# A change to a kernel

A Trainium2 kernel in raw Bass. Each change is traced through the code before it is run; then its result is given, and at the end why.

## The inputs

From the reference program:

~~~python
kernel_name = 'mk_gnn_ffn_d1_gnn_r8_c886e1'
~~~

The reference program's inputs, by name, type and shape:

~~~text
x: float32 [12500, 256]
src: int32 [200000]
dst: int32 [200000]
L0_gnn_W: float32 [256, 256]
L0_gnn_a_l: float32 [1, 4, 64]
L0_gnn_a_r: float32 [1, 4, 64]
L0_ffn_gamma: float32 [256]
L0_ffn_beta: float32 [256]
L0_ffn_Wr: float32 [256, 8]
L0_ffn_br: float32 [8]
L0_ffn_W1: float32 [8, 256, 512]
L0_ffn_b1: float32 [8, 512]
L0_ffn_W2: float32 [8, 512, 256]
L0_ffn_b2: float32 [8, 256]
~~~

## The kernel

This version passes the check below. Parts that the changes do not touch are left out, as marked.

~~~python
from contextlib import ExitStack
import concourse.bass as bass
from concourse import mybir
ALU = mybir.AluOpType
ACT = mybir.ActivationFunctionType
AX = mybir.AxisListType
F32, BF16, I32, U32, I16 = (mybir.dt.float32, mybir.dt.bfloat16, mybir.dt.int32, mybir.dt.uint32,
                            mybir.dt.int16)
P = 128
N, E, D = 12500, 200000, 256
HEADS, FEAT = 4, 64
HF1 = FEAT + 1
SUMS = HEADS * HF1
NT = -(-N // P)
LAST = N - (NT - 1) * P
GT = 4
GE = GT * P
NG = (E + NT * (GE - 1)) // GE
TT = NG * GT
CHUNK = 16
CFULL, REM = E // P, E % P
C = -(-E // (P * CHUNK)) * CHUNK
BLOCKS = [416, 384, 384, 384]
UB = 7
NPIECE = 3 * HEADS
ROW = D + HEADS + NPIECE // 2
BIG = float(2.0 ** 99)
SLOPE, EPS, TINY = 0.2, 1e-5, 1e-16
EXPERTS, HID = 8, 512
JUNK = (C - CFULL) * P
NO_LANE = 255
XPARTS = [0, 25, 50, 74, NT - 1]
assert sum(BLOCKS) == C and NT % UB == 0 and NG % 4 == 0 and all(b % (2 * CHUNK) == 0 for b in BLOCKS)
def gnn_moe(nc, x, src, dst, W, a_l, a_r, gamma, beta, Wr, br, W1, b1, W2, b2, out):
    hrows = nc.dram_tensor("hrows", [NT * P, ROW], F32, kind="Internal").ap()
    table = nc.dram_tensor("table", [P * TT + JUNK, 2], I32, kind="Internal").ap()
    table_lanes = table[0:P * TT, :].rearrange("(p t) w -> p (t w)", p=P)
    with ExitStack() as ctx:
        def sb(name, shape, dt=F32):
            return ctx.enter_context(nc.sbuf_tensor(name, shape, dt))
        def sem(name):
            return ctx.enter_context(nc.semaphore(name))
        class Region:
            def __init__(self, name, words):
                self.t, self.words, self.at = sb(name, [P, words]), words, 0
            def carve(self, cols, dt=F32, lanes=P):
                words = cols if dt != BF16 else -(-cols // 2)
                v = self.t[0:lanes, self.at:self.at + words]
                self.at += words
                assert self.at <= self.words, (self.at, self.words)
                return v if dt == F32 else v.bitcast(dt)
# ... lines 52 to 58 left out
        before = sb("before", [P, P])
        ones = sb("ones", [P, P])
        head_sel = sb("head_sel", [NPIECE, HEADS * P], BF16)
        big_ident = sb("big_ident", [P, P], BF16)
        ident_bf = sb("ident_bf", [P, P], BF16)
        eps_c = sb("eps_c", [P, 1])
        acc = sb("acc", [P, (NT + 1) * SUMS])
        state = sb("state", [P, (NT + 1) * 3 * HEADS])
        state_v = state[:, :].rearrange("p (b k h) -> p b k h", k=3, h=HEADS)
        bucket_of = sb("bucket_of", [1, NG], I32)
# ... lines 69 to 85 left out
        rows = [big.carve(GT * ROW) for _ in range(4)]
        recs = [big.carve(2 * GT, I32) for _ in range(4)]
        big.at = rows_at
        empty = big.carve(2 * TT, I32)
        empty_v = empty.rearrange("p (t w) -> p t w", w=2)
        big.at = 0
# ... lines 92 to 104 left out
        past = ring.carve(NG, lanes=NT)
# ... lines 106 to 116 left out
        ring.at = 0
        onehot = [ring.carve(GE) for _ in range(4)]
        turned = [ring.carve(GE) for _ in range(2)]
        absent = [ring.carve(GE, BF16) for _ in range(2)]
        pieces_t = [ring.carve(GE, BF16, lanes=NPIECE) for _ in range(2)]
        msg = [ring.carve(GT * SUMS) for _ in range(2)]
        gmax = ring.carve(HEADS)
        lsum = ring.carve(HEADS)
        look = [ring.carve(2 * HEADS) for _ in range(2)]
        fade = [ring.carve(HEADS) for _ in range(4)]
        fade_x = [ring.carve(HEADS) for _ in range(4)]
# ... lines 128 to 130 left out
        ring.at = 0
# ... lines 132 to 153 left out
        zps = ctx.enter_context(nc.psum_tensor("zps", [P, 4 * 512], F32))
        zb = [zps[:, 512 * i:512 * (i + 1)] for i in range(4)]
        tps = ctx.enter_context(nc.psum_tensor("tps", [P, 512], F32))
        pps = ctx.enter_context(nc.psum_tensor("pps", [P, 1024], BF16))
        qps = ctx.enter_context(nc.psum_tensor("qps", [P, 512], F32))
        sps = ctx.enter_context(nc.psum_tensor("sps", [P, 512], F32))
        s_src, s_dst, s_w, s_a, s_x = sem("s_src"), sem("s_dst"), sem("s_w"), sem("s_a"), sem("s_x")
        s_iota, s_const, s_pad = sem("s_iota"), sem("s_const"), sem("s_pad")
        s_empty, s_filled = sem("s_empty"), sem("s_filled")
        s_prep, s_wa, s_zero = sem("s_prep"), sem("s_wa"), sem("s_zero")
        s_eq, s_cnt, s_scan, s_merge, s_carry = (sem("s_eq"), sem("s_cnt"), sem("s_scan"),
                                                 sem("s_merge"), sem("s_carry"))
        s_totps, s_off, s_git, s_past, s_bmps, s_bmap = (sem("s_totps"), sem("s_off"), sem("s_git"),
                                                         sem("s_past"), sem("s_bmps"), sem("s_bmap"))
# ... lines 168 to 176 left out
        s_onehot, s_turnp, s_turned, s_absent = sem("s_onehot"), sem("s_turnp"), sem("s_turned"), sem("s_absent")
        s_piecep, s_piecet, s_z, s_zused = sem("s_piecep"), sem("s_piecet"), sem("s_z"), sem("s_zused")
        s_upd, s_look, s_q, s_qused = sem("s_upd"), sem("s_look"), sem("s_q"), sem("s_qused")
        s_fade, s_fadex, s_att, s_earg, s_ex = sem("s_fade"), sem("s_fadex"), sem("s_att"), sem("s_earg"), sem("s_ex")
        s_msg, s_sum, s_acc = sem("s_msg"), sem("s_sum"), sem("s_acc")
        s_den, s_mw, s_xr, s_gnn, s_x2 = sem("s_den"), sem("s_mw"), [sem("s_xr0"), sem("s_xr1")], sem("s_gnn"), sem("s_x2")
        s_mstat, s_mstd, s_mrstd = sem("s_mstat"), sem("s_mstd"), sem("s_mrstd")
        s_xn3, s_xt3p, s_xt3, s_lgp, s_r, s_gap = (sem("s_xn3"), sem("s_xt3p"), sem("s_xt3"), sem("s_lgp"),
# ... lines 185 to 189 left out
        block = ctx.enter_context(nc.Block())
        def at(q, r, d=0):
            q2, r2 = q + (r + d) // 4, (r + d) % 4
            return q2, r2, q2 * 4 + r2
        def ticks(eng, tick):
            for g in range(-1, 4):
                tick(g // 4, g % 4)
            with eng.Fori(1, NG // 4 - 1) as q:
                for r in range(4):
                    tick(q, r)
            for g in range(NG - 4, NG + 2):
                tick(g // 4, g % 4)
        def known(q, r, d):
            return not isinstance(q, int) or 0 <= 4 * q + r + d < NG
        def later(q, g, n):
            return not isinstance(q, int) or g >= n
        @block.sync
# ... lines 207 to 221 left out
            def stage_chunk(n, i, s, first):
                if not first:
                    sp.wait_ge(s_scat[s], i * 16 * CHUNK)
                sp.dma_start(stage_pos[s], pos_i[:, bass.ds(n * CHUNK, CHUNK)]).then_inc(s_staged[s], 16)
                sp.dma_start(stage_rec[s], rec[:, bass.ds(n * 2 * CHUNK, 2 * CHUNK)]).then_inc(s_staged[s], 16)
# ... lines 227 to 239 left out
            def load_records(q, r):
                if known(q, r, 0):
                    _, _, g = at(q, r)
                    if later(q, g, 4):
                        sp.wait_ge(s_onehot, g - 3)
                        sp.wait_ge(s_row[r], q * 16 * GT)
                    sp.dma_start(recs[r], table_lanes[:, bass.ds(g * 2 * GT, 2 * GT)]).then_inc(s_rec[r], 16)
# ... lines 247 to 260 left out
            def load_x(t, s, i, lanes, first):
                if not first:
                    sp.wait_ge(s_x2, t - 1)
                sp.dma_start(xr[s][0:lanes, :], x[bass.ds(t * P, lanes), :]).then_inc(s_xr[s], 16)
# ... lines 265 to 271 left out
            def store_out(g, tiles, lanes):
                for t in range(tiles):
                    sp.wait_ge(s_y, (g * 4) * EXPERTS + tiles * (EXPERTS - 1) + t + 1)
                    ln = lanes if t == tiles - 1 else P
                    sp.dma_start(out[bass.ds((g * 4 + t) * P, ln), :], y_s[t][0:ln, :]).then_inc(s_out[t], 16)
# ... lines 277 to 282 left out
        def _(pool):
# ... lines 284 to 291 left out
            def scatter_chunk(i, s):
                pool.wait_ge(s_staged[s], (i + 1) * 32)
                pool.sem_inc(s_poolpassed, 1)
                for c in range(CHUNK):
                    nc.gpsimd.indirect_dma_start(
                        table, bass.IndirectOffsetOnAxis(stage_pos[s][:, c:c + 1], 0),
                        stage_rec[s][:, 2 * c:2 * c + 2], None).then_inc(s_scat[s], 16)
# ... lines 299 to 301 left out
            for s in range(2):
                pool.wait_ge(s_hst[s], 16 * (NT // 2))
            def gather(q, r):
                _, _, g = at(q, r)
                if later(q, g, 4):
                    pool.wait_ge(s_msg, g - 3)
                pool.wait_ge(s_rec[r], q * 16 + 16)
                pool.sem_inc(s_poolpassed, 1)
                for t in range(GT):
                    nc.gpsimd.indirect_dma_start(
                        rows[r][:, t * ROW:(t + 1) * ROW], None, hrows,
                        bass.IndirectOffsetOnAxis(recs[r][:, 2 * t + 1:2 * t + 2], 0)).then_inc(s_row[r], 16)
            for r in range(4):
                gather(0, r)
# ... lines 316 to 319 left out
        def _(pe):
            pe.wait_ge(s_const, 3)
            pe.wait_ge(s_cnt, NT)
            nc.tensor.matmul(sps[:, 0:NT], before[:, :], counts, start=True, stop=True)
            nc.tensor.matmul(sps[:, P:P + NT], ones[:, :], counts, start=True, stop=True).then_inc(s_totps, 1)
            pe.wait_ge(s_off, 5)
            nc.tensor.transpose(tps[0:NT, 0:P], gincl, ident[:, :]).then_inc(s_git, 1)
            pe.wait_ge(s_past, 2)
            nc.tensor.matmul(qps[:, 0:NG], ones[0:NT, :], past, start=True, stop=True).then_inc(s_bmps, 1)
            pe.wait_ge(s_wa, 8)
            def turn_x(t, s, first):
                pe.wait_ge(s_xn, t + 1)
                if not first:
                    pe.wait_ge(s_xts, t - 1)
                for k in range(2):
                    mm = nc.tensor.transpose(zb[s][:, k * P:(k + 1) * P], xn[s][:, k * P:(k + 1) * P], ident[:, :])
                mm.then_inc(s_xtp, 1)
            def project(t, s, first):
                pe.wait_ge(s_xts, t + 1)
                if not first:
                    pe.wait_ge(s_hs, t - 1)
                for k in range(2):
                    mm = nc.tensor.matmul(zb[2 + s][:, 0:D + 2 * HEADS], xt[s][:, k * P:(k + 1) * P], wa_v[:, k, :],
                                          start=(k == 0), stop=(k == 1))
                mm.then_inc(s_hp, 1)
# ... lines 345 to 358 left out
            def turn(q, r):
                q1, r1, g = at(q, r, 1)
                pe.wait_ge(s_onehot, g + 1)
                if later(q1, g, 1):
                    pe.wait_ge(s_turned, g)
                for t in range(GT):
                    mm = nc.tensor.transpose(tps[:, t * P:(t + 1) * P], onehot[r1][:, t * P:(t + 1) * P], ident[:, :])
                mm.then_inc(s_turnp, 1)
                pe.wait_ge(s_row[r1], q1 * 16 * GT + 16 * GT)
                if later(q1, g, 1):
                    pe.wait_ge(s_piecet, g)
                for t in range(GT):
                    a = t * ROW + D + HEADS
                    mm = nc.tensor.transpose(pps[0:NPIECE, t * P:(t + 1) * P],
                                             rows[r1][:, a:a + NPIECE // 2].bitcast(BF16), ident_bf[:, :])
                mm.then_inc(s_piecep, 1)
            def lookup(q, r):
                _, _, g = at(q, r)
                pe.wait_ge(s_look, g + 1)
                pe.wait_ge(s_turned, g + 1)
                if later(q, g, 1):
                    pe.wait_ge(s_qused, g)
                for t in range(GT):
                    mm = nc.tensor.matmul(qps[:, t * 2 * HEADS:(t + 1) * 2 * HEADS], turned[r % 2][:, t * P:(t + 1) * P],
                                          look[r % 2], start=True, stop=True)
                mm.then_inc(s_q, 1)
            def spread(q, r):
                q1, r1, g = at(q, r, 1)
                if later(q1, g, 1):
                    pe.wait_ge(s_zused, g)
                pe.wait_ge(s_piecet, g + 1)
                pe.wait_ge(s_absent, g + 1)
                for h in range(HEADS):
                    for t in range(GT):
                        part = zb[h][:, t * P:(t + 1) * P]
                        nc.tensor.matmul(part, head_sel[:, h * P:(h + 1) * P], pieces_t[r1 % 2][:, t * P:(t + 1) * P],
                                         start=True, stop=False)
                        mm = nc.tensor.matmul(part, absent[r1 % 2][:, t * P:(t + 1) * P], big_ident[:, :],
                                              start=False, stop=True)
                mm.then_inc(s_z, 1)
            def add_up(q, r):
                _, r1, g = at(q, r, -1)
                pe.wait_ge(s_msg, g + 1)
                if later(q if isinstance(q, int) else q, g if isinstance(q, int) else 1, 1):
                    pe.wait_ge(s_acc, g)
                for t in range(GT):
                    mm = nc.tensor.matmul(sps[:, 0:SUMS], onehot[r1][:, t * P:(t + 1) * P],
                                          msg[r1 % 2][:, t * SUMS:(t + 1) * SUMS], start=(t == 0), stop=(t == GT - 1))
                mm.then_inc(s_sum, 1)
            def tick(q, r):
                if known(q, r, 1):
                    turn(q, r)
                if known(q, r, 0):
                    lookup(q, r)
                if known(q, r, 1):
                    spread(q, r)
                if known(q, r, -1):
                    add_up(q, r)
            ticks(pe, tick)
            pe.wait_ge(s_acc, NG)
            pe.wait_ge(s_mw, 128)
            def turn_tokens(g, tiles):
                for t in range(tiles):
                    pe.wait_ge(s_xn3, g * 4 + t + 1)
                    for k in range(2):
                        mm = nc.tensor.transpose(zb[k][:, t * P:(t + 1) * P], xn3[t % 2][:, k * P:(k + 1) * P], ident[:, :])
                    mm.then_inc(s_xt3p, 1)
            def route(g, tiles):
                pe.wait_ge(s_xt3, g * 2 + 2)
                for t in range(tiles):
                    pe.wait_ge(s_r, (g * 4 + t) * 5)
                    nc.tensor.matmul(tps[:, 0:EXPERTS], xt3_v[:, 0, t * P:(t + 1) * P], wr_s[:, 0:EXPERTS], start=True, stop=False)
                    nc.tensor.matmul(tps[:, 0:EXPERTS], xt3_v[:, 1, t * P:(t + 1) * P], wr_s[:, EXPERTS:2 * EXPERTS], start=False, stop=False)
                    nc.tensor.matmul(tps[:, 0:EXPERTS], ones[0:1, :], br_s, start=False, stop=True).then_inc(s_lgp, 1)
            def experts(g, tiles):
                w = tiles * P
                for e in range(EXPERTS):
                    for m in range(HID // P):
                        n = (g * EXPERTS + e) * 4 + m
                        pe.wait_ge(s_hid, n - 1) if not (isinstance(n, int) and n < 2) else None
                        for k in range(2):
                            mm = nc.tensor.matmul(zb[2 + m % 2][:, 0:w], w1_v[:, e, k, m * P:(m + 1) * P], xt3_v[:, k, 0:w],
                                                  start=(k == 0), stop=(k == 1))
                        mm.then_inc(s_hidp, 1)
                    pe.wait_ge(s_hid, (g * EXPERTS + e) * 4 + 4)
                    for t in range(tiles):
                        n = g * 4 * EXPERTS + e * tiles + t
                        ybank = (qps, sps)[(e * tiles + t) % 2]
                        if not (isinstance(n, int) and n < 2):
                            pe.wait_ge(s_y, n - 1)
                        for m in range(HID // P):
                            nc.tensor.matmul(ybank[:, 0:D], ht[m][:, t * P:(t + 1) * P], w2_v[:, e, m, :], start=(m == 0), stop=False)
                        nc.tensor.matmul(ybank[:, 0:D], ones[0:1, :], b2_s[:, e * D:(e + 1) * D], start=False, stop=True).then_inc(s_yp, 1)
            def mix(g, tiles):
                turn_tokens(g, tiles)
                route(g, tiles)
                experts(g, tiles)
# ... lines 456 to 460 left out
        def _(act):
            act.wait_ge(s_mv, 6)
            nc.scalar.activation(rstd[:, :], var[:, :], ACT.Sqrt, bias=eps_c[:, :]).then_inc(s_std, 1)
            def copy_xt(t, s, first):
                act.wait_ge(s_xtp, t + 1)
                if not first:
                    act.wait_ge(s_hp, t - 1)
                nc.scalar.activation(xt[s], zb[s][:, 0:D], ACT.Copy).then_inc(s_xts, 1)
            def copy_h(t, s, first):
                act.wait_ge(s_hp, t + 1)
                if not first:
                    act.wait_ge(s_hst[s], t // 2 * 16 if isinstance(t, int) else i16(t))
                nc.scalar.activation(state_v[:, t, 0, :] if isinstance(t, int) else
                                     state[:, bass.ds(t * 3 * HEADS, HEADS)],
                                     zb[2 + s][:, D + HEADS:D + 2 * HEADS], ACT.Copy)
                nc.scalar.activation(hst[s][:, 0:D + HEADS], zb[2 + s][:, 0:D + HEADS], ACT.Copy).then_inc(s_hs, 1)
            def i16(t):
                return halves[0] * 16
            def store_h(t, s):
                act.wait_ge(s_piece, t + 1)
                act.dma_start(hrows[bass.ds(t * P, P), :], hst[s]).then_inc(s_hst[s], 16)
# ... lines 482 to 501 left out
            store_h(NT - 1, 1)
            act.wait_ge(s_zero, 4)
            def tick(q, r):
                if known(q, r, 1):
                    q1, r1, g = at(q, r, 1)
                    act.wait_ge(s_onehot, g + 1)
                    if later(q1, g, 2):
                        act.wait_ge(s_z, g - 1)
                        act.wait_ge(s_q, g - 1)
                    nc.scalar.activation(absent[r1 % 2], onehot[r1], ACT.Copy, bias=-1.0).then_inc(s_absent, 1)
                    act.wait_ge(s_turnp, g + 1)
                    nc.scalar.activation(turned[r1 % 2], tps[:, :], ACT.Copy).then_inc(s_turned, 1)
                    act.wait_ge(s_piecep, g + 1)
                    nc.scalar.activation(pieces_t[r1 % 2], pps[0:NPIECE, 0:GE], ACT.Copy).then_inc(s_piecet, 1)
                if known(q, r, 0):
                    _, _, g = at(q, r)
                    act.wait_ge(s_fade, g + 1)
                    if later(q, g, 4):
                        act.wait_ge(s_acc, g - 3)
                    nc.scalar.activation(fade_x[r], fade[r], ACT.Exp).then_inc(s_fadex, 1)
                    act.wait_ge(s_earg, g + 1)
                    if later(q, g, 2):
                        act.wait_ge(s_sum, g - 1)
                    nc.scalar.activation(msg[r % 2].rearrange("p (n f) -> p n f", f=HF1)[:, :, FEAT], e_arg[r % 2],
                                         ACT.Exp).then_inc(s_ex, 1)
# ... lines 527 to 556 left out
        def _(dve):
# ... lines 558 to 561 left out
            v.memset(empty_v[:, :, 1], N).then_inc(s_empty, 1)
            v.memset(acc[:, (NT - 1) * D:NT * D], 0.0).then_inc(s_pad, 1)
            v.memset(eps_c[:, :], EPS)
            v.memset(ones[:, :], 1.0).then_inc(s_const, 1)
            v.memset(ones_row, 1.0).then_inc(s_prep, 1)
            dve.wait_ge(s_iota, 6)
            v.tensor_scalar(ident[:, :], iota_free[:, :], iota_lane[:, :], None, ALU.is_equal).then_inc(s_const, 1)
            v.tensor_scalar(before[:, :], iota_free[:, :], iota_lane[:, :], None, ALU.is_gt).then_inc(s_const, 1)
            v.tensor_scalar(piece_and[:, :], piece_i[:, :], HEADS - 1, None, ALU.bitwise_and).then_inc(s_const, 1)
            dve.wait_ge(s_const, 4)
            v.tensor_copy(piece_head[:, :], piece_and[:, :]).then_inc(s_const, 1)
# ... lines 573 to 584 left out
            def count(b, s, first):
                if not first:
                    dve.wait_ge(s_cnt, b - 1)
                v.tensor_scalar(eq[s], buck, iota_free[:, bass.ds(b, 1)], None, ALU.is_equal, ALU.add,
                                accum_out=counts[:, bass.ds(b, 1)]).then_inc(s_cnt, 1)
# ... lines 590 to 607 left out
            dve.wait_ge(s_off, 7)
            v.tensor_tensor(offs, groups, sps[:, 0:NT], ALU.add).then_inc(s_off, 1)
            dve.wait_ge(s_git, 1)
            v.tensor_copy(gincl_t, tps[0:NT, 0:1]).then_inc(s_past, 1)
            dve.wait_ge(s_past, 1)
            v.tensor_scalar(past, iota_group, gincl_t, None, ALU.is_ge).then_inc(s_past, 1)
            dve.wait_ge(s_bmps, 1)
            v.tensor_copy(bucket_of[:, :], qps[0:1, 0:NG]).then_inc(s_bmap, 1)
            dve.wait_ge(s_off, 8)
            base = NT
            c0 = 0
            for k, cols in enumerate(BLOCKS):
                cs = slice(c0, c0 + cols)
                def match(b, s):
                    v.tensor_scalar(eq[s][:, 0:cols], buck[:, cs], iota_free[:, bass.ds(b, 1)], None,
                                    ALU.is_equal).then_inc(s_eq, 1)
                def scan(b, n, s):
                    dve.wait_ge(s_eq, n + 1)
                    v.tensor_tensor_scan(cum[s][:, 0:cols], ones_row[:, 0:cols], eq[s][:, 0:cols],
                                         offs[:, bass.ds(b, 1)], ALU.mult, ALU.add).then_inc(s_scan, 1)
                def merge(b, n, s, first):
                    dve.wait_ge(s_prep, 5)
                    dve.wait_ge(s_scan, n + 1)
                    v.tensor_copy(offs[:, bass.ds(b, 1)], cum[s][:, cols - 1:cols]).then_inc(s_carry, 1)
                    dve.wait_ge(s_prep, 5)
                    if not first:
                        dve.wait_ge(s_merge, n)
                    v.copy_predicated(pos[:, cs], eq[s][:, 0:cols].bitcast(I16), cum[s][:, 0:cols]).then_inc(s_merge, 1)
                def step(b, n, s):
                    dve.wait_ge(s_merge, n - 1)
                    dve.wait_ge(s_carry, n - 1)
                    match(b, s)
                    merge(b - 1, n - 1, 1 - s, False)
                    scan(b, n, s)
# ... lines 642 to 696 left out
            def moments(sem, n):
                v.tensor_tensor(mean[:, :], stats_v[:, :, 1], stats_v[:, :, 4], ALU.add).then_inc(sem, 1)
                v.tensor_tensor(rstd[:, :], stats_v[:, :, 1], stats_v[:, :, 4], ALU.subtract).then_inc(sem, 1)
                v.tensor_tensor(var[:, :], stats_v[:, :, 2], stats_v[:, :, 5], ALU.add).then_inc(sem, 1)
                dve.wait_ge(sem, n + 3)
                v.tensor_scalar(mean[:, :], mean[:, :], 0.5, None, ALU.mult).then_inc(sem, 1)
                v.scalar_tensor_tensor(rstd[:, :], rstd[:, :], 0.25, rstd[:, :], ALU.mult, ALU.mult).then_inc(sem, 1)
                dve.wait_ge(sem, n + 5)
                v.scalar_tensor_tensor(var[:, :], var[:, :], 1.0 / D, rstd[:, :], ALU.mult, ALU.add).then_inc(sem, 1)
                dve.wait_ge(sem, n + 6)
# ... lines 707 to 710 left out
            def normalize(t, s, first):
                if not first:
                    dve.wait_ge(s_xtp, t - 1)
                v.tensor_scalar(xn[s], acc[:, bass.ds(t * D, D)], mean[:, bass.ds(t, 1)], rstd[:, bass.ds(t, 1)],
                                ALU.subtract, ALU.mult).then_inc(s_xn, 1)
# ... lines 716 to 747 left out
            for s in range(2):
                dve.wait_ge(s_hst[s], 16 * (NT // 2))
            v.tensor_scalar(state_v[:, :, 2, :], state_v[:, :, 1, :], SLOPE, None, ALU.mult).then_inc(s_zero, 1)
            dve.wait_ge(s_zero, 4)
            A0 = NT * 4
            def bucket(g):
                return dve.value_load(bucket_of[0:1, bass.ds(g, 1)], min_val=0, max_val=NT)
            def accumulate(q, r):
                _, r1, g = at(q, r, -2)
                b = bucket(g)
                dve.wait_ge(s_sum, g + 1)
                dve.wait_ge(s_fadex, g + 1)
                for h in range(HEADS):
                    a = acc[:, bass.ds(b * SUMS + h * HF1, HF1)]
                    ins = v.scalar_tensor_tensor(a, a, fade_x[r1][:, h:h + 1], sps[:, h * HF1:(h + 1) * HF1], ALU.mult, ALU.add)
                ins.then_inc(s_acc, 1)
            def one_hot(q, r):
                q1, r1, g = at(q, r, 1)
                dve.wait_ge(s_rec[r1], q1 * 16 + 16)
                if later(q1, g, 4):
                    dve.wait_ge(s_sum, g - 3)
                lanes = recs[r1].rearrange("p (t w) -> p t w", w=2)[:, :, 0:1]
                v.tensor_tensor(onehot[r1].rearrange("p (t n) -> p t n", n=P),
                                iota_free[:, :].unsqueeze(1).to_broadcast([P, GT, P]),
                                lanes.to_broadcast([P, GT, P]), ALU.is_equal).then_inc(s_onehot, 1)
            def maxima(q, r):
                _, _, g = at(q, r)
                dve.wait_ge(s_z, g + 1)
                v.tensor_reduce(gmax, zps[:, :].rearrange("p (h e) -> p h e", h=HEADS), AX.X, ALU.max).then_inc(s_zused, 1)
                b = bucket(g)
                l, mr, me = (state[:, bass.ds(b * 3 * HEADS + k * HEADS, HEADS)] for k in range(3))
                dve.wait_ge(s_zero, 4)
                if later(q, g, 2):
                    dve.wait_ge(s_q, g - 1)
                if later(q, g, 4):
                    dve.wait_ge(s_fadex, g - 3)
                dve.wait_ge(s_zused, g + 1)
                n = g * 5
                v.tensor_copy(look[r % 2][:, 0:HEADS], l).then_inc(s_upd, 1)
                v.tensor_tensor(mr, mr, gmax, ALU.max).then_inc(s_upd, 1)
                dve.wait_ge(s_upd, n + 2)
                v.tensor_tensor(lsum, l, mr, ALU.add).then_inc(s_upd, 1)
                dve.wait_ge(s_upd, n + 3)
                v.scalar_tensor_tensor(look[r % 2][:, HEADS:2 * HEADS], lsum, SLOPE, lsum, ALU.mult, ALU.max).then_inc(s_look, 1)
                dve.wait_ge(s_look, g + 1)
                v.tensor_tensor(fade[r], me, look[r % 2][:, HEADS:2 * HEADS], ALU.subtract).then_inc(s_fade, 1)
                dve.wait_ge(s_zero, 4)
                dve.wait_ge(s_fade, g + 1)
                v.tensor_copy(me, look[r % 2][:, HEADS:2 * HEADS]).then_inc(s_upd, 1)
                dve.sem_inc(s_upd, 1)
            def messages(q, r):
                q1, r1, g = at(q, r, -1)
                dve.wait_ge(s_ex, g + 1)
                m = msg[r1 % 2].rearrange("p (t h f) -> p t h f", t=GT, f=HF1)
                hv = rows[r1].rearrange("p (t c) -> p t c", c=ROW)[:, :, 0:D].rearrange("p t (h f) -> p t h f", f=FEAT)
                v.tensor_tensor(m[:, :, :, 0:FEAT], hv, m[:, :, :, FEAT:HF1].to_broadcast([P, GT, HEADS, FEAT]),
                                ALU.mult).then_inc(s_msg, 1)
            def attend(q, r):
                _, _, g = at(q, r)
                n = A0 + 2 * g
                dve.wait_ge(s_q, g + 1)
                if later(q, g, 1):
                    dve.wait_ge(s_earg, g)
                qv = qps[:, 0:GT * 2 * HEADS].rearrange("p (t k h) -> p t k h", k=2, h=HEADS)
                rv = rows[r].rearrange("p (t c) -> p t c", c=ROW)[:, :, D:D + HEADS]
                es, ea, eg = (u.rearrange("p (t h) -> p t h", h=HEADS) for u in (e_sum, e_act, e_arg[r % 2]))
                v.tensor_tensor(es, rv, qv[:, :, 0, :], ALU.add).then_inc(s_att, 1)
                dve.wait_ge(s_att, n + 1)
                v.scalar_tensor_tensor(e_act, e_sum, SLOPE, e_sum, ALU.mult, ALU.max).then_inc(s_att, 1)
                dve.wait_ge(s_att, n + 2)
                if later(q, g, 2):
                    dve.wait_ge(s_ex, g - 1)
                v.tensor_tensor(eg, ea, qv[:, :, 1, :], ALU.subtract).then_inc(s_earg, 1)
                dve.wait_ge(s_earg, g + 1)
                dve.sem_inc(s_qused, 1)
            def tick(q, r):
                if known(q, r, -2):
                    accumulate(q, r)
                if known(q, r, 1):
                    one_hot(q, r)
                if known(q, r, 0):
                    maxima(q, r)
                if known(q, r, -1):
                    messages(q, r)
                if known(q, r, 0):
                    attend(q, r)
            ticks(dve, tick)
            dve.wait_ge(s_acc, NG)
            sums = acc[:, 0:NT * SUMS].rearrange("p (n f) -> p n f", f=HF1)
            v.tensor_scalar(den, sums[:, :, FEAT], TINY, None, ALU.max).then_inc(s_den, 1)
            dve.wait_ge(s_den, 1)
            v.reciprocal(den, den).then_inc(s_den, 1)
            dve.wait_ge(s_den, 2)
            def residual(t, i, s, last):
                a = acc[:, bass.ds(t * SUMS, SUMS)].rearrange("p (h f) -> p h f", f=HF1)[:, :, 0:FEAT]
                d = den[:, bass.ds(t * HEADS, HEADS)]
                v.tensor_tensor(a, a, d.unsqueeze(2).to_broadcast([P, HEADS, FEAT]), ALU.mult).then_inc(s_gnn, 1)
                dve.wait_ge(s_xr[s], i * 16 + 16)
                dve.wait_ge(s_gnn, t + 1)
                ln = LAST if last else P
                v.tensor_tensor(a[0:ln], a[0:ln], xr[s][0:ln].rearrange("p (h f) -> p h f", f=FEAT), ALU.add).then_inc(s_x2, 1)
                dve.wait_ge(s_x2, t + 1)
                dve.wait_ge(s_den, 2)
                v.bn_stats(stats[:, bass.ds(t * 6, 6)], a).then_inc(s_stat, 1)
# ... lines 852 to 869 left out
            def mix(g, tiles):
# ... lines 871 to 880 left out
                for t in range(tiles):
# ... lines 882 to 902 left out
                    for j in range(2):
                        v.tensor_scalar(sel[j], iota_free[:, 0:EXPERTS], topf[:, j:j + 1], wtop[:, j:j + 1],
                                        ALU.is_equal, ALU.mult).then_inc(s_wfull, 1)
                    dve.wait_ge(s_wfull, k + 4)
                    v.tensor_tensor(wfull[t], sel[0], sel[1], ALU.add).then_inc(s_wfull, 1)
                    dve.wait_ge(s_wfull, k + 5)
                for e in range(EXPERTS):
                    for t in range(tiles):
                        n = base * EXPERTS + e * tiles + t
                        ybank = (qps, sps)[(e * tiles + t) % 2]
                        a = acc[:, bass.ds((base + t) * SUMS, SUMS)].rearrange("p (h f) -> p h f", f=HF1)[:, :, 0:FEAT]
                        yt = y_s[t].rearrange("p (h f) -> p h f", f=FEAT)
                        dve.wait_ge(s_yp, n + 1)
                        if e == 0 and not (isinstance(g, int) and g == 0):
                            dve.wait_ge(s_out[t], g * 16)
                        if e > 0:
                            dve.wait_ge(s_y, n - tiles + 1)
                        v.scalar_tensor_tensor(yt, ybank[:, 0:D].rearrange("p (h f) -> p h f", f=FEAT), wfull[t][:, e:e + 1],
                                               a if e == 0 else yt, ALU.mult, ALU.add).then_inc(s_y, 1)
# ... lines 922 to 925 left out
_INS = ["x", "src", "dst", "L0_gnn_W", "L0_gnn_a_l", "L0_gnn_a_r", "L0_ffn_gamma", "L0_ffn_beta", "L0_ffn_Wr",
        "L0_ffn_br", "L0_ffn_W1", "L0_ffn_b1", "L0_ffn_W2", "L0_ffn_b2"]
def kernel(**inputs):
# ... lines 929 to 934 left out
    for name in _INS:
        a = _np.ascontiguousarray(inputs[name])
        arrays[f"in_{name}_dram"] = a
        args.append(nc.dram_tensor(f"in_{name}_dram", a.shape, _mybir.dt.from_np(a.dtype), kind="ExternalInput").ap())
    args.append(nc.dram_tensor("out_dram", (N, D), F32, kind="ExternalOutput").ap())
# ... lines 940 to 943 left out
~~~

## The check

Each version is built for the chip and then run in the instruction-level simulator with its race detector on. The run must end, and the outputs must be finite and agree with the reference within bounds. A version can fail by a data race, a semaphore race, a deadlock, NaN or inf, wrong values, a read of memory that it has not written, or a refusal by the build. The simulator fills memory that was never written with NaN and refuses most reads of bytes that still belong to an earlier tile. The race detector takes semaphore waits and drains, with what follows from them, as order. Queue order serves between TensorE's matmuls and transposes, except in the row-tile case below; on another engine it does not order a compute instruction's write after an earlier compute instruction's read, whatever the distance. It also counts as data races, when nothing orders them, two engines on one PSUM bank and 32-partition quadrant, reads included; two matmuls from different row tiles of one tiling mode into one bank and quadrant; and two Pool instructions in which different Q7 cores both read or both write the same 16 partitions, the cores being counted from each operand's start partition. A wait on an engine's compute instruction covers its earlier compute instructions. Most reads of SBUF or PSUM bytes last written under another tensor's name are refused, padding included.

## Change 1, to the kernel above

~~~diff
--- before.py
+++ after.py
@@ -15,6 +15,7 @@
 LAST = N - (NT - 1) * P
 GT = 4
 GE = GT * P
+DT = 2
 NG = (E + NT * (GE - 1)) // GE
 TT = NG * GT
 CHUNK = 16
@@ -62,6 +63,7 @@
         big_ident = sb("big_ident", [P, P], BF16)
         ident_bf = sb("ident_bf", [P, P], BF16)
         eps_c = sb("eps_c", [P, 1])
+        zero_c = sb("zero_c", [P, HEADS])
         acc = sb("acc", [P, (NT + 1) * SUMS])
         state = sb("state", [P, (NT + 1) * 3 * HEADS])
         state_v = state[:, :].rearrange("p (b k h) -> p b k h", k=3, h=HEADS)
@@ -155,8 +157,9 @@
         zb = [zps[:, 512 * i:512 * (i + 1)] for i in range(4)]
         tps = ctx.enter_context(nc.psum_tensor("tps", [P, 512], F32))
         pps = ctx.enter_context(nc.psum_tensor("pps", [P, 1024], BF16))
-        qps = ctx.enter_context(nc.psum_tensor("qps", [P, 512], F32))
-        sps = ctx.enter_context(nc.psum_tensor("sps", [P, 512], F32))
+        qps = pps[:, 512:1024].bitcast(F32)
+        sums_ps = [ctx.enter_context(nc.psum_tensor(f"sums_ps{i}", [P, 512], F32)) for i in range(2)]
+        sps, bps = sums_ps
         s_src, s_dst, s_w, s_a, s_x = sem("s_src"), sem("s_dst"), sem("s_w"), sem("s_a"), sem("s_x")
         s_iota, s_const, s_pad = sem("s_iota"), sem("s_const"), sem("s_pad")
         s_empty, s_filled = sem("s_empty"), sem("s_filled")
@@ -178,7 +181,7 @@
         s_piecep, s_piecet, s_z, s_zused = sem("s_piecep"), sem("s_piecet"), sem("s_z"), sem("s_zused")
         s_upd, s_look, s_q, s_qused = sem("s_upd"), sem("s_look"), sem("s_q"), sem("s_qused")
         s_fade, s_fadex, s_att, s_earg, s_ex = sem("s_fade"), sem("s_fadex"), sem("s_att"), sem("s_earg"), sem("s_ex")
-        s_msg, s_sum, s_acc = sem("s_msg"), sem("s_sum"), sem("s_acc")
+        s_msga, s_msg, s_sum, s_acc = sem("s_msga"), sem("s_msg"), sem("s_sum"), sem("s_acc")
         s_den, s_mw, s_xr, s_gnn, s_x2 = sem("s_den"), sem("s_mw"), [sem("s_xr0"), sem("s_xr1")], sem("s_gnn"), sem("s_x2")
         s_mstat, s_mstd, s_mrstd = sem("s_mstat"), sem("s_mstd"), sem("s_mrstd")
         s_xn3, s_xt3p, s_xt3, s_lgp, s_r, s_gap = (sem("s_xn3"), sem("s_xt3p"), sem("s_xt3"), sem("s_lgp"),
@@ -192,12 +195,12 @@
             q2, r2 = q + (r + d) // 4, (r + d) % 4
             return q2, r2, q2 * 4 + r2
         def ticks(eng, tick):
-            for g in range(-1, 4):
+            for g in range(-2, 4):
                 tick(g // 4, g % 4)
             with eng.Fori(1, NG // 4 - 1) as q:
                 for r in range(4):
                     tick(q, r)
-            for g in range(NG - 4, NG + 2):
+            for g in range(NG - 4, NG + 3):
                 tick(g // 4, g % 4)
         def known(q, r, d):
             return not isinstance(q, int) or 0 <= 4 * q + r + d < NG
@@ -304,7 +307,8 @@
             def gather(q, r):
                 _, _, g = at(q, r)
                 if later(q, g, 4):
-                    pool.wait_ge(s_msg, g - 3)
+                    pool.wait_ge(s_msg, (g - 3) * 2)
+                    pool.wait_ge(s_msga, g - 3)
                 pool.wait_ge(s_rec[r], q * 16 + 16)
                 pool.sem_inc(s_poolpassed, 1)
                 for t in range(GT):
@@ -325,7 +329,7 @@
             pe.wait_ge(s_off, 5)
             nc.tensor.transpose(tps[0:NT, 0:P], gincl, ident[:, :]).then_inc(s_git, 1)
             pe.wait_ge(s_past, 2)
-            nc.tensor.matmul(qps[:, 0:NG], ones[0:NT, :], past, start=True, stop=True).then_inc(s_bmps, 1)
+            nc.tensor.matmul(bps[:, 0:NG], ones[0:NT, :], past, start=True, stop=True).then_inc(s_bmps, 1)
             pe.wait_ge(s_wa, 8)
             def turn_x(t, s, first):
                 pe.wait_ge(s_xn, t + 1)
@@ -382,38 +386,38 @@
                     mm = nc.tensor.matmul(qps[:, t * 2 * HEADS:(t + 1) * 2 * HEADS], turned[r % 2][:, t * P:(t + 1) * P],
                                           look[r % 2], start=True, stop=True)
                 mm.then_inc(s_q, 1)
-            def spread(q, r):
+            def spread(q, r, half):
                 q1, r1, g = at(q, r, 1)
                 if later(q1, g, 1):
-                    pe.wait_ge(s_zused, g)
-                pe.wait_ge(s_piecet, g + 1)
-                pe.wait_ge(s_absent, g + 1)
-                for h in range(HEADS):
-                    for t in range(GT):
-                        part = zb[h][:, t * P:(t + 1) * P]
-                        nc.tensor.matmul(part, head_sel[:, h * P:(h + 1) * P], pieces_t[r1 % 2][:, t * P:(t + 1) * P],
-                                         start=True, stop=False)
-                        mm = nc.tensor.matmul(part, absent[r1 % 2][:, t * P:(t + 1) * P], big_ident[:, :],
-                                              start=False, stop=True)
+                    pe.wait_ge(s_zused, g * 2 - 1 + half)
+                if half == 0:
+                    pe.wait_ge(s_piecet, g + 1)
+                    pe.wait_ge(s_absent, g + 1)
+                for h in (2 * half, 2 * half + 1):
+                    nc.tensor.matmul(zb[h], head_sel[:, h * P:(h + 1) * P], pieces_t[r1 % 2], start=True, stop=False)
+                    mm = nc.tensor.matmul(zb[h], big_ident[:, :], absent[r1 % 2], start=False, stop=True)
                 mm.then_inc(s_z, 1)
             def add_up(q, r):
-                _, r1, g = at(q, r, -1)
-                pe.wait_ge(s_msg, g + 1)
-                if later(q if isinstance(q, int) else q, g if isinstance(q, int) else 1, 1):
-                    pe.wait_ge(s_acc, g)
+                q2, r2, g = at(q, r, -2)
+                pe.wait_ge(s_msga, g + 1)
+                pe.wait_ge(s_msg, g * 2 + 2)
+                if later(q, g, 2):
+                    pe.wait_ge(s_acc, g - 1)
                 for t in range(GT):
-                    mm = nc.tensor.matmul(sps[:, 0:SUMS], onehot[r1][:, t * P:(t + 1) * P],
-                                          msg[r1 % 2][:, t * SUMS:(t + 1) * SUMS], start=(t == 0), stop=(t == GT - 1))
+                    mm = nc.tensor.matmul(sums_ps[r2 % 2][:, 0:SUMS], onehot[r2][:, t * P:(t + 1) * P],
+                                          msg[r2 % 2][:, t * SUMS:(t + 1) * SUMS], start=(t == 0), stop=(t == GT - 1))
                 mm.then_inc(s_sum, 1)
             def tick(q, r):
                 if known(q, r, 1):
                     turn(q, r)
+                if known(q, r, -2):
+                    add_up(q, r)
+                if known(q, r, 1):
+                    spread(q, r, 0)
                 if known(q, r, 0):
                     lookup(q, r)
                 if known(q, r, 1):
-                    spread(q, r)
-                if known(q, r, -1):
-                    add_up(q, r)
+                    spread(q, r, 1)
             ticks(pe, tick)
             pe.wait_ge(s_acc, NG)
             pe.wait_ge(s_mw, 128)
@@ -443,7 +447,7 @@
                     pe.wait_ge(s_hid, (g * EXPERTS + e) * 4 + 4)
                     for t in range(tiles):
                         n = g * 4 * EXPERTS + e * tiles + t
-                        ybank = (qps, sps)[(e * tiles + t) % 2]
+                        ybank = (bps, sps)[(e * tiles + t) % 2]
                         if not (isinstance(n, int) and n < 2):
                             pe.wait_ge(s_y, n - 1)
                         for m in range(HID // P):
@@ -504,15 +508,24 @@
             def tick(q, r):
                 if known(q, r, 1):
                     q1, r1, g = at(q, r, 1)
-                    act.wait_ge(s_onehot, g + 1)
                     if later(q1, g, 2):
-                        act.wait_ge(s_z, g - 1)
+                        act.wait_ge(s_z, (g - 1) * 2)
                         act.wait_ge(s_q, g - 1)
-                    nc.scalar.activation(absent[r1 % 2], onehot[r1], ACT.Copy, bias=-1.0).then_inc(s_absent, 1)
                     act.wait_ge(s_turnp, g + 1)
-                    nc.scalar.activation(turned[r1 % 2], tps[:, :], ACT.Copy).then_inc(s_turned, 1)
+                    nc.scalar.activation(absent[r1 % 2], tps[:, :], ACT.Copy, bias=-1.0).then_inc(s_absent, 1)
                     act.wait_ge(s_piecep, g + 1)
                     nc.scalar.activation(pieces_t[r1 % 2], pps[0:NPIECE, 0:GE], ACT.Copy).then_inc(s_piecet, 1)
+                    nc.scalar.activation(turned[r1 % 2], tps[:, :], ACT.Copy).then_inc(s_turned, 1)
+                if known(q, r, -1):
+                    q1, r1, g = at(q, r, -1)
+                    act.wait_ge(s_ex, g + 1)
+                    for t in range(DT, GT):
+                        for h in range(HEADS):
+                            a = t * SUMS + h * HF1
+                            ins = nc.scalar.activation(msg[r1 % 2][:, a:a + FEAT],
+                                                       rows[r1][:, t * ROW + h * FEAT:t * ROW + (h + 1) * FEAT],
+                                                       ACT.Copy, scale=msg[r1 % 2][:, a + FEAT:a + HF1])
+                    ins.then_inc(s_msga, 1)
                 if known(q, r, 0):
                     _, _, g = at(q, r)
                     act.wait_ge(s_fade, g + 1)
@@ -562,6 +575,7 @@
             v.memset(empty_v[:, :, 1], N).then_inc(s_empty, 1)
             v.memset(acc[:, (NT - 1) * D:NT * D], 0.0).then_inc(s_pad, 1)
             v.memset(eps_c[:, :], EPS)
+            v.memset(zero_c[:, :], 0.0)
             v.memset(ones[:, :], 1.0).then_inc(s_const, 1)
             v.memset(ones_row, 1.0).then_inc(s_prep, 1)
             dve.wait_ge(s_iota, 6)
@@ -612,7 +626,7 @@
             dve.wait_ge(s_past, 1)
             v.tensor_scalar(past, iota_group, gincl_t, None, ALU.is_ge).then_inc(s_past, 1)
             dve.wait_ge(s_bmps, 1)
-            v.tensor_copy(bucket_of[:, :], qps[0:1, 0:NG]).then_inc(s_bmap, 1)
+            v.tensor_copy(bucket_of[:, :], bps[0:1, 0:NG]).then_inc(s_bmap, 1)
             dve.wait_ge(s_off, 8)
             base = NT
             c0 = 0
@@ -752,17 +766,8 @@
             A0 = NT * 4
             def bucket(g):
                 return dve.value_load(bucket_of[0:1, bass.ds(g, 1)], min_val=0, max_val=NT)
-            def accumulate(q, r):
-                _, r1, g = at(q, r, -2)
-                b = bucket(g)
-                dve.wait_ge(s_sum, g + 1)
-                dve.wait_ge(s_fadex, g + 1)
-                for h in range(HEADS):
-                    a = acc[:, bass.ds(b * SUMS + h * HF1, HF1)]
-                    ins = v.scalar_tensor_tensor(a, a, fade_x[r1][:, h:h + 1], sps[:, h * HF1:(h + 1) * HF1], ALU.mult, ALU.add)
-                ins.then_inc(s_acc, 1)
             def one_hot(q, r):
-                q1, r1, g = at(q, r, 1)
+                q1, r1, g = at(q, r, 2)
                 dve.wait_ge(s_rec[r1], q1 * 16 + 16)
                 if later(q1, g, 4):
                     dve.wait_ge(s_sum, g - 3)
@@ -772,36 +777,59 @@
                                 lanes.to_broadcast([P, GT, P]), ALU.is_equal).then_inc(s_onehot, 1)
             def maxima(q, r):
                 _, _, g = at(q, r)
-                dve.wait_ge(s_z, g + 1)
-                v.tensor_reduce(gmax, zps[:, :].rearrange("p (h e) -> p h e", h=HEADS), AX.X, ALU.max).then_inc(s_zused, 1)
                 b = bucket(g)
                 l, mr, me = (state[:, bass.ds(b * 3 * HEADS + k * HEADS, HEADS)] for k in range(3))
-                dve.wait_ge(s_zero, 4)
+                for half in range(2):
+                    dve.wait_ge(s_z, g * 2 + 1 + half)
+                    v.tensor_reduce(gmax[:, 2 * half:2 * half + 2],
+                                    zps[:, half * 1024:(half + 1) * 1024].rearrange("p (h e) -> p h e", h=2),
+                                    AX.X, ALU.max).then_inc(s_zused, 1)
+                n = g * 4
+                lk = look[r % 2]
+                if later(q, g, 1):
+                    dve.wait_ge(s_upd, n)
                 if later(q, g, 2):
                     dve.wait_ge(s_q, g - 1)
+                v.tensor_tensor(lk[:, 0:HEADS], l, zero_c[:, :], ALU.add).then_inc(s_upd, 1)
+                dve.wait_ge(s_zused, g * 2 + 2)
+                v.tensor_tensor(mr, mr, gmax, ALU.max).then_inc(s_upd, 1)
+                yield
+                dve.wait_ge(s_upd, n + 2)
+                v.tensor_tensor(lsum, l, mr, ALU.add).then_inc(s_upd, 1)
+                yield
+                dve.wait_ge(s_upd, n + 3)
+                v.scalar_tensor_tensor(lk[:, HEADS:2 * HEADS], lsum, SLOPE, lsum, ALU.mult, ALU.max).then_inc(s_look, 1)
+                yield
                 if later(q, g, 4):
                     dve.wait_ge(s_fadex, g - 3)
-                dve.wait_ge(s_zused, g + 1)
-                n = g * 5
-                v.tensor_copy(look[r % 2][:, 0:HEADS], l).then_inc(s_upd, 1)
-                v.tensor_tensor(mr, mr, gmax, ALU.max).then_inc(s_upd, 1)
-                dve.wait_ge(s_upd, n + 2)
-                v.tensor_tensor(lsum, l, mr, ALU.add).then_inc(s_upd, 1)
-                dve.wait_ge(s_upd, n + 3)
-                v.scalar_tensor_tensor(look[r % 2][:, HEADS:2 * HEADS], lsum, SLOPE, lsum, ALU.mult, ALU.max).then_inc(s_look, 1)
                 dve.wait_ge(s_look, g + 1)
-                v.tensor_tensor(fade[r], me, look[r % 2][:, HEADS:2 * HEADS], ALU.subtract).then_inc(s_fade, 1)
-                dve.wait_ge(s_zero, 4)
+                v.tensor_tensor(fade[r], me, lk[:, HEADS:2 * HEADS], ALU.subtract).then_inc(s_fade, 1)
+                yield
                 dve.wait_ge(s_fade, g + 1)
-                v.tensor_copy(me, look[r % 2][:, HEADS:2 * HEADS]).then_inc(s_upd, 1)
-                dve.sem_inc(s_upd, 1)
+                v.tensor_tensor(me, lk[:, HEADS:2 * HEADS], zero_c[:, :], ALU.add).then_inc(s_upd, 1)
+            def accumulate(q, r):
+                _, r3, g = at(q, r, -3)
+                b = bucket(g)
+                dve.wait_ge(s_sum, g + 1)
+                dve.wait_ge(s_fadex, g + 1)
+                if later(q, g, 1):
+                    dve.wait_ge(s_acc, g)
+                for h in range(HEADS):
+                    a = acc[:, bass.ds(b * SUMS + h * HF1, HF1)]
+                    ins = v.scalar_tensor_tensor(a, a, fade_x[r3][:, h:h + 1],
+                                                 sums_ps[r3 % 2][:, h * HF1:(h + 1) * HF1], ALU.mult, ALU.add)
+                    if h == HEADS - 1:
+                        ins.then_inc(s_acc, 1)
+                    yield
             def messages(q, r):
                 q1, r1, g = at(q, r, -1)
                 dve.wait_ge(s_ex, g + 1)
                 m = msg[r1 % 2].rearrange("p (t h f) -> p t h f", t=GT, f=HF1)
                 hv = rows[r1].rearrange("p (t c) -> p t c", c=ROW)[:, :, 0:D].rearrange("p t (h f) -> p t h f", f=FEAT)
-                v.tensor_tensor(m[:, :, :, 0:FEAT], hv, m[:, :, :, FEAT:HF1].to_broadcast([P, GT, HEADS, FEAT]),
-                                ALU.mult).then_inc(s_msg, 1)
+                for a, b in ((0, DT // 2), (DT // 2, DT)):
+                    v.tensor_tensor(m[:, a:b, :, 0:FEAT], hv[:, a:b], m[:, a:b, :, FEAT:HF1].to_broadcast([P, b - a, HEADS, FEAT]),
+                                    ALU.mult).then_inc(s_msg, 1)
+                    yield
             def attend(q, r):
                 _, _, g = at(q, r)
                 n = A0 + 2 * g
@@ -812,25 +840,30 @@
                 rv = rows[r].rearrange("p (t c) -> p t c", c=ROW)[:, :, D:D + HEADS]
                 es, ea, eg = (u.rearrange("p (t h) -> p t h", h=HEADS) for u in (e_sum, e_act, e_arg[r % 2]))
                 v.tensor_tensor(es, rv, qv[:, :, 0, :], ALU.add).then_inc(s_att, 1)
+                yield
                 dve.wait_ge(s_att, n + 1)
                 v.scalar_tensor_tensor(e_act, e_sum, SLOPE, e_sum, ALU.mult, ALU.max).then_inc(s_att, 1)
+                yield
                 dve.wait_ge(s_att, n + 2)
                 if later(q, g, 2):
                     dve.wait_ge(s_ex, g - 1)
                 v.tensor_tensor(eg, ea, qv[:, :, 1, :], ALU.subtract).then_inc(s_earg, 1)
-                dve.wait_ge(s_earg, g + 1)
-                dve.sem_inc(s_qused, 1)
             def tick(q, r):
-                if known(q, r, -2):
-                    accumulate(q, r)
-                if known(q, r, 1):
+                up = maxima(q, r) if known(q, r, 0) else iter(())
+                add = accumulate(q, r) if known(q, r, -3) else iter(())
+                for _ in range(5):
+                    next(up, None)
+                    next(add, None)
+                ms = messages(q, r) if known(q, r, -1) else iter(())
+                at_ = attend(q, r) if known(q, r, 0) else iter(())
+                next(ms, None)
+                next(at_, None)
+                next(ms, None)
+                next(at_, None)
+                if known(q, r, 2):
                     one_hot(q, r)
-                if known(q, r, 0):
-                    maxima(q, r)
-                if known(q, r, -1):
-                    messages(q, r)
-                if known(q, r, 0):
-                    attend(q, r)
+                next(at_, None)
+                next(ms, None)
             ticks(dve, tick)
             dve.wait_ge(s_acc, NG)
             sums = acc[:, 0:NT * SUMS].rearrange("p (n f) -> p n f", f=HF1)
@@ -909,7 +942,7 @@
                 for e in range(EXPERTS):
                     for t in range(tiles):
                         n = base * EXPERTS + e * tiles + t
-                        ybank = (qps, sps)[(e * tiles + t) % 2]
+                        ybank = (bps, sps)[(e * tiles + t) % 2]
                         a = acc[:, bass.ds((base + t) * SUMS, SUMS)].rearrange("p (h f) -> p h f", f=HF1)[:, :, 0:FEAT]
                         yt = y_s[t].rearrange("p (h f) -> p h f", f=FEAT)
                         dve.wait_ge(s_yp, n + 1)
~~~

### Trace

1. The diff in order.
 - Constant `DT = 2`; new SBUF `zero_c`.
 - `qps` becomes the upper half of `pps`, 256 fp32 columns; `sums_ps[0..1]` = `sps, bps`.
 - New semaphore `s_msga`; `ticks` runs from -2 to NG+2.
 - `gather` waits on `s_msg` at twice the count, and on `s_msga`.
 - The bucket map and the expert banks move from `qps` to `bps`.
 - `spread` is halved, with its operands swapped; `add_up` lags by 2 on two banks; the PE tick is reordered.
 - ACT makes `absent` from `tps` and half the messages.
 - DVE: `one_hot` leads by 2, `accumulate` lags by 3, and `accumulate`, `maxima`, `messages` and `attend` become generators. `attend` loses two lines.

2. Sizes. NG = (200000 + 98·511)//512 = 250078//512 = 488, divisible by 4. The map needs 488 columns; `bps` has 512. PSUM: `zps` 4 banks, `tps` 1, `pps` 1, sums 2, which is 8 of 8. `zero_c` adds 16 bytes per partition. This closes.

3. `zero_c` is memset on DVE before `ones`, whose increment goes to `s_const`. DVE later waits `s_const` 4, and PE waits `s_const` 3 before work that DVE in turn waits on. The write is long done before `maxima(0)`, under the same name.

4. `spread`. Group 1 half 0 waits `s_zused` 1 and half 1 waits 2; `maxima(0)` gives 1 and 2. Group g waits 2g-1 and 2g, which are the two halves of g-1. Half 0 uses banks 0 and 1, the same as the reduce over `zps[:, 0:1024]`. For the swapped matmul, `absent` is now [lane, edge], because it copies `tps` with bias -1. `big_ident` as the stationary operand gives [lane, edge] out, N = 512, one bank. The values are unchanged.

5. ACT and `absent`. `absent` for group 2 waits `s_z` 2 and `s_q` 1, so both halves of spread 0 are past. `turned` is written last, and `turn` waits `s_turned` before rewriting `tps`, so both `tps` reads are covered. This closes.

6. `maxima`. Increments of `s_upd` per group are look, mr, lsum and me: 4, matching `n = g * 4`. Group 1 waits 4 before touching `look`; inside, n+2 covers `mr` and n+3 covers `lsum`. `gmax` of group 1 is rewritten after DVE waited n+2 in group 0, which covers its read. `me` is overwritten after `s_fade`. This closes.

7. Messages. `s_msg` rises twice a group: `add_up(g)` waits 2g+2 and `gather` waits 2(g-3). ACT takes t = 2, 3 and DVE t = 0, 1, so the written columns are disjoint. ACT waits `s_ex` g+1 before using its own Exp result as `scale`, an fp32 [128,1] operand. The message slot is reused after `s_sum` g-1 at the Exp. This closes.

8. `add_up` and `accumulate`. `sums_ps[g % 2]` is rewritten for group 2 after `s_acc` 1, that is, group 0. `accumulate(487)` runs in tick 490 = NG+2, the last one. `one_hot(4)` in tick 2 waits `s_sum` 1, and `add_up(0)` stands in PE tick 2 after `turn(3)`, whose one-hot came in DVE tick 1. No cycle here.

9. `attend` lost `dve.wait_ge(s_earg, g + 1)` and `dve.sem_inc(s_qused, 1)`. Which waits go with that increment? `lookup` still holds, above its hunk's context and unaltered, `if later(q, g, 1): pe.wait_ge(s_qused, g)`. The hunks before and after keep an offset of 4 lines, so nothing there moved.
 Group 0: `later(0, 0, 1)` is false, so no wait. `lookup(0)` raises `s_q` to 1.
 Group 1: `pe.wait_ge(s_qused, 1)`. The only printed increment was the removed line, and the new `attend` increments `s_att` and `s_earg` alone. The value stays 0, and PE stops in tick 1 after `turn(2)` and `spread(2, 0)`.
 Middle, g = 200, would need 200; last, g = 487, would need 487. Neither is reached.

10. What follows the stop. DVE in tick 1 needs `s_z` 4 for the second half of `maxima(1)`, but `spread(2... )` of tick 1 is not what supplies it: group 1's halves were issued in tick 0, so `s_z` 4 arrives. `attend(1)` then waits `s_q` 2, which `lookup(1)` never gives. ACT waits for `s_earg` 2 from that `attend`. All three stand still, and the output is never stored.

11. The shared bank. Are `pps` transposes ordered against reads of `qps`? Within a tick, `spread(g+1, 0)` waits `s_piecet` before `lookup(g)`, so ACT's `pps` read precedes that write. The other direction: `turn(2)` in PE tick 1 waits `s_onehot` 3, `s_turned` 2, `s_row[2]` and `s_piecet` 2. DVE issues `one_hot(2)` in tick 0 before the last third of `attend(0)`, which reads `qv[:, :, 1, :]`. No wait in `turn(2)` covers that read. Both touch quadrant 0 of one bank, and the Trainium skill says that a TensorE write beside a VectorE read of one bank and quadrant is a collision, even at disjoint columns. So this pair is unordered too, and it lies before `lookup(1)`. In time the small subtraction follows `one_hot` at once, while PE first does four `tps` transposes, so an actual overlap is unlikely; by order alone the pair is open.

12. Weighing. The missing `s_qused` increment stops PE at `lookup(1)` on every schedule, with no timing in it. The unordered bank pair of step 11 is the rival: a detector that reports at once could name it earlier. The certain fault ranks first, so the forecast is a run that hangs in the second group, with a data race as the second choice.

Verdict before the run: it deadlocks (chance of passing: 2 in 100).

### Result

The version failed with a data race.

~~~text
PsumBankConflict: PSUM bank conflict (core 0): PE WRITE(pps) and the earlier DVE READ(pps) both use PSUM bank 5, partitions 0-31, and nothing orders them: the earlier instruction is DVE instruction #2434 and engine PE is only synchronized with DVE instructions through #2433.
Prior Instruction I-4059 : DVE TensorTensor wait:S[s_att]>=394 out=[dt.float32@ring_set+6264:[[7900, 128], [1, 16]]] in=[dt.float32@ring_set+6248:[[7900, 128], [1, 16]], dt.float32@pps_set+260:[[512, 128], [8, 4], [1, 4]]] op=AluOpType.subtract  update:S[s_earg]++1
Current Instruction I-879 :  PE Matmult wait:S[s_piecet]>=2 out=[dt.bfloat16@pps_set:[[1024, 12], [1, 128]]] in=[dt.bfloat16@ident_bf_set:[[128, 128], [1, 128]], dt.bfloat16@big_set+24104:[[32768, 128], [1, 12]]] start_tensor_calc=True stop_tensor_calc=True is_transpose=True tile_size=(128, 32) tile_position=(0, 0) 
~~~

## Trying a fix

Step 11 found this: `turn(2)`, I-879, waits `s_piecet` 2, while I-4059, the last read in `attend(0)`, is DVE #2434 and PE is ordered only through #2433. `turn` needs `s_earg`. Step 9's missing `s_qused` increment also remains, so `lookup` must take `s_earg`.

~~~diff
--- before.py
+++ after.py
@@ -372,4 +372,6 @@
                 if later(q1, g, 1):
                     pe.wait_ge(s_piecet, g)
+                if later(q1, g, 2):
+                    pe.wait_ge(s_earg, g - 1)
                 for t in range(GT):
                     a = t * ROW + D + HEADS
@@ -382,5 +384,5 @@
                 pe.wait_ge(s_turned, g + 1)
                 if later(q, g, 1):
-                    pe.wait_ge(s_qused, g)
+                    pe.wait_ge(s_earg, g)
                 for t in range(GT):
                     mm = nc.tensor.matmul(qps[:, t * 2 * HEADS:(t + 1) * 2 * HEADS], turned[r % 2][:, t * P:(t + 1) * P],
~~~

`s_earg` g - 1 puts both reads of `attend(g-2)` before the `pps` transposes of `turn(g)`; `s_earg` g does so for `lookup(g)` and `attend(g-1)`. Each awaited `attend` belongs to the preceding tick, so no cycle arises. ACT's `pps` read is held before the next lookup by `spread`. The main risk is a further fault in the reordered ticks or in left-out lines, which the early stop hid; the printed waits recount well. Chance of passing: 87 in 100.

The patched version passed the check.

The run confirms that the patched order passes; the patched version was not run on a chip. It cures the fault, giving up the overlap of `turn`'s `pps` transposes with the tail of `attend` two groups earlier. In `lookup` the new wait adds no order of its own: up to group 486 `turn` has already waited as far, and at group 487 the wait on `s_look` already covers `attend(486)`; neither hunk was run alone, and the hang was never observed.

## Why change 1 failed

The rule comes from the check: two engines on one PSUM bank and 32-partition quadrant need an order, reads included. Before the change `qps` had a bank of its own. The second fault has its own rule: a wait needs an increment that reaches its count. A chip is exposed to the first too: the PSUM page says such a write beside a read raises `PSUM_COLLISION` even at disjoint columns. Actual overlap in time: not run.

The trace in hindsight. Step 12 went wrong. Step 11 had the exact pair and rightly called it open by order, but added that an overlap in time was "unlikely", and step 12 ranked it second. The checker asks for order, not overlap, so the missing wait is as certain as the hang.

Position decides between them. In the PE tick `turn(q, r)` stands before `lookup(q, r)`, so in tick 1 the write of group 2 comes before `lookup(1)` can stop on `pe.wait_ge(s_qused, g)`. Step 9 itself says that PE stops "after `turn(2)`", which already put the race first.

The hang of steps 9 and 10 follows from the printed lines, but the failing run ended before reaching it, so it was not seen. The patched version does not have it, because its `lookup` waits on `s_earg` instead.

To carry over. When a change merges two PSUM tensors into one bank, check every access to either half against every other engine's accesses to the other half in the same 32-partition quadrant, reads against reads included, and take only the order that waits and drains, with what follows from them, give. If a hang is found as well, compare where the two faults stand in the engine's issue order before ranking them.
